# Attention scores in two stacked f32r matmuls per head: new K and Q operand tiles, their PSUM evictions and their semaphore counts

A Trainium2 kernel in raw Bass, reviewed for correctness before it was run.

## The reference

~~~python
import numpy as np
import jax
import jax.numpy as jnp
def _softmax(x, axis=-1):
    return jax.nn.softmax(x, axis=axis)
def _gelu(x):
    return jax.nn.gelu(x, approximate=True)
def _silu(x):
    return jax.nn.silu(x)
def _sigmoid(x):
    return jax.nn.sigmoid(x)
def _layernorm(x, axis=-1, eps=1e-05):
    m = jnp.mean(x, axis=axis, keepdims=True)
    v = jnp.var(x, axis=axis, keepdims=True)
    return (x - m) / jnp.sqrt(v + eps)
def _scatter_add(tgt, idx, src, axis=0):
    return tgt.at[idx].add(src)
def _segment_sum(src, seg, n):
    return jax.ops.segment_sum(src, seg, n)
kernel_name = 'mk_cond_resid_d2_seqx_r2_36115d'
def setup_inputs(seed: int=0):
    np.random.seed(seed)
    _w = jnp.asarray
    def _rec_inputs():
        import jax
        import jax.numpy as jnp
        _rk = jax.random.key(seed)
        x = -7.109e-05 + 0.9999 * jax.random.normal(jax.random.fold_in(_rk, 1), (32, 128, 1024), jnp.float32)
        _lenS = 128 - jax.random.randint(jax.random.fold_in(_rk, 7), (32,), 0, max(1, 128 // 4) + 1, jnp.int32)
        _lenS2 = 128 - jax.random.randint(jax.random.fold_in(_rk, 8), (32,), 0, max(1, 128 // 4) + 1, jnp.int32)
        itok_B_1_198 = jax.random.randint(jax.random.fold_in(_rk, 11), (32,), 1, 199, jnp.int32)
        cond_1 = jax.random.uniform(jax.random.fold_in(_rk, 12), (32, 1), jnp.float32, 0.0, 1.37214)
        return (x, itok_B_1_198, cond_1)
    x, itok_B_1_198, cond_1 = _rec_inputs()
    def _L0_cond_setup():
        import jax, jax.numpy as jnp
        import numpy as np
        B, C, T = (128, 128, 1024)
        S, D = (200, 128)
        key = jax.random.key(seed)
        k1, k2, k3 = jax.random.split(key, 3)
        x = jax.random.normal(k1, (B, C, T), dtype=jnp.float32)
        conditions = jax.random.randint(k2, (B,), 0, S, dtype=jnp.int64)
        weights = jax.random.normal(k3, (S, C, D), dtype=jnp.float32) / jnp.sqrt(jnp.float32(C))
        return {'x': x, 'conditions': conditions, 'weights': weights}
    _L0_cond_all = _L0_cond_setup()
    _L0_cond_in = {k: v for k, v in _L0_cond_all.items() if k in ('weights',)}
    del _L0_cond_all
    def _L1_cond_setup():
        import jax, jax.numpy as jnp
        import numpy as np
        B, S, D_MODEL, NHEAD = (4, 1024, 1024, 16)
        HEAD_DIM = D_MODEL // NHEAD
        key = jax.random.key(seed)
        ks = jax.random.split(key, 6)
        scale = 1.0 / np.sqrt(D_MODEL)
        return {'hidden_states': jax.random.normal(ks[0], (B, S, D_MODEL), dtype=jnp.float32), 'attention_precision': jax.random.uniform(ks[1], (B, 1, 1), dtype=jnp.float32, minval=0.5, maxval=2.0), 'Wq': jax.random.normal(ks[2], (D_MODEL, D_MODEL), dtype=jnp.float32) * scale, 'Wk': jax.random.normal(ks[3], (D_MODEL, D_MODEL), dtype=jnp.float32) * scale, 'Wv': jax.random.normal(ks[4], (D_MODEL, D_MODEL), dtype=jnp.float32) * scale, 'Wo': jax.random.normal(ks[5], (D_MODEL, D_MODEL), dtype=jnp.float32) * scale}
    _L1_cond_all = _L1_cond_setup()
    _L1_cond_in = {k: v for k, v in _L1_cond_all.items() if k in ('Wq', 'Wk', 'Wv', 'Wo')}
    del _L1_cond_all
    return {'x': x, 'itok_B_1_198': itok_B_1_198, 'cond_1': cond_1, 'L0_cond_weights': _L0_cond_in['weights'], 'L1_cond_Wq': _L1_cond_in['Wq'], 'L1_cond_Wk': _L1_cond_in['Wk'], 'L1_cond_Wv': _L1_cond_in['Wv'], 'L1_cond_Wo': _L1_cond_in['Wo']}
def reference(x, itok_B_1_198, cond_1, L0_cond_weights, L1_cond_Wq, L1_cond_Wk, L1_cond_Wv, L1_cond_Wo):
    import jax
    import jax.numpy as jnp
    def _L0_cond_ref(x, conditions, weights):
        import jax, jax.numpy as jnp
        import numpy as np
        B, C, T = (128, 128, 1024)
        S, D = (200, 128)
        w = weights[conditions]
        return jnp.einsum('bct,bcd->bdt', x, w)
    def _L1_cond_ref(hidden_states, attention_precision, Wq, Wk, Wv, Wo):
        import jax, jax.numpy as jnp
        import numpy as np
        B, S, D_MODEL, NHEAD = (4, 1024, 1024, 16)
        HEAD_DIM = D_MODEL // NHEAD
        b, s, _ = hidden_states.shape
        def proj(x, W):
            y = jnp.einsum('bsd,ed->bse', x, W)
            return y.reshape(b, s, NHEAD, HEAD_DIM).transpose(0, 2, 1, 3)
        q = proj(hidden_states, Wq)
        k = proj(hidden_states, Wk)
        v = proj(hidden_states, Wv)
        beta = jnp.minimum(attention_precision, 4.0)[:, None]
        q = q * beta
        scores = jnp.einsum('bhqd,bhkd->bhqk', q, k) / np.sqrt(HEAD_DIM)
        causal = jnp.tril(jnp.ones((s, s), dtype=bool))
        scores = jnp.where(causal, scores, jnp.finfo(scores.dtype).min)
        attn = jax.nn.softmax(scores, axis=-1)
        out = jnp.einsum('bhqk,bhkd->bhqd', attn, v)
        out = out.transpose(0, 2, 1, 3).reshape(b, s, D_MODEL)
        return jnp.einsum('bsd,ed->bse', out, Wo)
    x = x + _L0_cond_ref(x, itok_B_1_198, L0_cond_weights)
    x = x + _L1_cond_ref(x, cond_1[:, None, :], L1_cond_Wq, L1_cond_Wk, L1_cond_Wv, L1_cond_Wo)
    return x
_drawn_inputs = setup_inputs
def setup_inputs(seed=0):
    import zlib
    import numpy as np
    out = dict(_drawn_inputs(seed))
    spreads = {}
    factors = {}
    for name, (base, spread) in spreads.items():
        noise = np.random.default_rng([zlib.crc32(name.encode()), seed]).standard_normal(out[name].shape)
        drawn = base * np.exp(spread * noise) if base else spread * noise
        out[name] = jnp.asarray(drawn.astype(out[name].dtype))
    for name, factor in factors.items():
        out[name] = (out[name] * factor).astype(out[name].dtype)
    return out
~~~

## The kernel before

This version passed the check below.

Parts that the change does not touch are left out, as marked.

~~~python
from contextlib import ExitStack
import numpy as np
import concourse.bass as bass
from concourse import mybir
B, S, D, H, HD = 32, 128, 1024, 16, 64
GB = 4
NG = B // GB
T = GB * S
DC = D // 128
NC = 4
NW = 200
NEG = -3.0e38
NGRP = 2 * NG
STEPS = 64
PAIR = 28
NP = B // 2
T_SEV = 64
T_ATT = T_SEV + PAIR * (NP - 2)
T_END = T_ATT + NGRP * STEPS
N_OUT = GB * 2
T_PAIR = T_END + N_OUT * DC
NPAIR = (NG - 1) * GB // 2
T_OUT = T_PAIR + NPAIR * PAIR
TICK = 4
T_START = -14
GROUP = (7, 0, 1, 2, 3, 4, 5, 6, 6, 7, 0, 1, 2, 3, 4, 5)
# ... lines 27 to 33 left out
def cond_attention(nc, x, idx, cond, w0, wq, wk, wv, wo, mask_d, ident_d, out):
    f32, f32r, i32 = mybir.dt.float32, mybir.dt.float32r, mybir.dt.int32
    ACT, ALU, AX = mybir.ActivationFunctionType, mybir.AluOpType, mybir.AxisListType.X
    pe, act, dve, pool, sp = nc.tensor, nc.scalar, nc.vector, nc.gpsimd, nc.sync
    x1_d = nc.dram_tensor("x1_scratch", [B, 128, D], f32).ap()
    xth_d = nc.dram_tensor("xth_scratch", [NG, 128, DC * T], f32).ap()
    xtl_d = nc.dram_tensor("xtl_scratch", [NG, 128, DC * T], f32).ap()
    v_d = nc.dram_tensor("v_scratch", [2, NG, 128, GB * 512], f32).ap()
    wh_d = nc.dram_tensor("wh_scratch", [4, 128, DC * 512], f32).ap()
    wl_d = nc.dram_tensor("wl_scratch", [4, 128, DC * 512], f32).ap()
    at_d = nc.dram_tensor("at_scratch", [NG, 128, DC * T], f32).ap()
    woh_d = nc.dram_tensor("woh_scratch", [8, 128, 4 * 512], f32).ap()
    wol_d = nc.dram_tensor("wol_scratch", [8, 128, 4 * 512], f32).ap()
    with ExitStack() as ctx:
        def sb(name, shape, dt=f32, where=ctx):
            return where.enter_context(nc.sbuf_tensor("t_" + name, shape, dt))
        def pb(name):
            return ctx.enter_context(nc.psum_tensor("p_" + name, [128, 512], f32))
        def sem(name):
            return ctx.enter_context(nc.semaphore(name))
# ... lines 54 to 59 left out
        XH = [sb("XH0", [128, DC, T], f32r)]
        XL = [sb("XL0", [128, DC, T], f32r)]
        WSH, WSL = [None] * 7, [None] * 7
# ... lines 63 to 65 left out
        with ExitStack() as early:
            for n in range(3):
                slot(n, early)
            with nc.sbuf_tensor("t_W0a", [128, DC, 512], f32) as tile:
                W0 = [tile]
            slot(3, early)
        WH, WL = [], []
# ... lines 73 to 75 left out
        with ExitStack() as early:
            slot(4, early)
            with nc.sbuf_tensor("t_W0b", [128, DC, 512], f32) as tile:
# ... lines 79 to 84 left out
        with nc.sbuf_tensor("t_Y1", [128, DC, 256], f32) as tile:
            Y1 = tile
        with nc.sbuf_tensor("t_VV0", [128, GB, 8, 128], f32r) as tile:
            VV = [tile]
        VH = [sb("VH0", [128, GB, 512], f32r)]
        with nc.sbuf_tensor("t_R1", [128, 2, D], f32) as tile:
            R1 = tile
        VL = [sb("VL0", [128, GB, 512], f32r)]
        with ExitStack() as early:
            SH = sb("SH", [128, 4, 512], f32r, early)
            SL = sb("SL", [128, 4, 512], f32r, early)
        with ExitStack() as early:
            BH = sb("BH", [128, 4, 512], f32r, early)
            BL = sb("BL", [128, 4, 512], f32r, early)
        with nc.sbuf_tensor("t_VV1", [128, GB, 8, 128], f32r) as tile:
# ... lines 100 to 102 left out
        with ExitStack() as early:
            XR = sb("XR", [128, DC, 256], f32, early)
            with nc.sbuf_tensor("t_TS1", [128, 4, 512], f32) as tile:
                TS = [None, tile]
            GA = sb("GA", [128, 3, 512], f32, early)
            SUM = sb("SUM", [128, 3, 512], f32, early)
            VR = sb("VR", [128, 4, 512], f32, early)
            with nc.sbuf_tensor("t_TS0", [128, 4, 512], f32) as tile:
                TS[0] = tile
            PR = [sb(f"PR{n}", [128, 512], f32, early) for n in range(2)]
            PRH = sb("PRH", [128, 512], f32r, early)
            TT = sb("TT", [128, 2, DC, 32], f32, early)
            XT = [sb(f"XT{n}", [128, D], f32, early) for n in range(3)]
# ... lines 116 to 118 left out
            wh = sb("wh", [128, 128], f32r, early)
            wl = sb("wl", [128, 128], f32r, early)
        with nc.sbuf_tensor("t_VX", [128, GB, 512], f32) as tile:
            VX = tile
        WEH = sb("WEH", [128, 4, 512], f32r)
        with nc.sbuf_tensor("t_TB", [128, 4, 8, 32], f32) as tile:
            TB = tile
            with nc.sbuf_tensor("t_PT2", [128, GB, 256], f32) as tile:
                PT2 = tile
        WEL = sb("WEL", [128, 4, 512], f32r)
        PT = sb("PT", [128, GB, 256])
        xr = [sb(f"xr{n}", [128, D]) for n in range(2)]
        PP = sb("PP", [128, GB, 2, 128])
        with nc.sbuf_tensor("t_LATE", [128, 4, 512], f32) as tile:
            LATE = tile
        KH = sb("KH", [128, GB, 256], f32r)
        KL = sb("KL", [128, GB, 256], f32r)
        QH = sb("QH", [128, T], f32r)
        QL = sb("QL", [128, T], f32r)
        with nc.sbuf_tensor("t_PS", [128, 8, 2, 128], f32r) as tile:
            PS = tile
        PTH = sb("PTH", [128, GB, 256], f32r)
        PTL = sb("PTL", [128, GB, 256], f32r)
        AT = sb("AT", [128, 2, 2, 128])
        AC = sb("AC", [128, 2, 2, 128])
        with nc.sbuf_tensor("t_WR", [128, 2, 512], f32) as tile:
            WR = tile
        OH = sb("OH", [128, 512], f32r)
        OL = sb("OL", [128, 512], f32r)
        PJ = [pb(f"PJ{n}") for n in range(3)]
        SC = [pb("SC0"), pb("SC1")]
        PV2 = ctx.enter_context(nc.psum_tensor("p_PV", [128, 2, 512], f32))
        PV = [PV2[:, 0, :], PV2[:, 1, :]]
        LP = pb("LP")
# ... lines 153 to 317 left out
        for j in range(NGRP):
            t0 = T_ATT + STEPS * j
            for c in range(NC):
# ... lines 321 to 339 left out
                for k in range(2):
                    P = 2 * n + k
# ... lines 342 to 376 left out
        O_PLACE = (0, 1, 2, 3, 0, 1, 3, 2)
# ... lines 378 to 426 left out
        XHP, XLP = ([t[:].rearrange("p d t -> p (d t)").rearrange("p (b d t) -> p b d t", b=2, d=DC) for t in ts] for ts in (XH, XL))
# ... lines 428 to 448 left out
        T_PLACE = (0, 1, 3, 2)
        T_SLOT = (4, 3, 1, 5)
        def raw_x(p, b, k):
            return XR[:, 4 * k:4 * k + 4, b * 128:(b + 1) * 128]
        ACT_MOVES = ((0, 5, 7), (0, 5, 7))
# ... lines 454 to 476 left out
        def wait_x_free(engine, bb):
# ... lines 478 to 484 left out
            if turned_by_dve(bb - 2):
                engine.wait_ge(dve_X, 2 * (bb - 2) + 2)
        def x_sum(i):
            return (four(SUM[:, 0, :]), four(SUM[:, 1, :]), raw_x(0, 1, 0), four(SUM[:, 2, :]))[i]
        S_ORDER = (1, 2, 0, 3)
# ... lines 490 to 510 left out
            return flat[:, 1024 * n:1024 * n + 1024].rearrange("p (d e) -> p d e", d=DC)
        def x_at_(j):
            return j % 2 if j < NG else (j + 1) % 2
        OPERAND = (0, 4, 1, 5, 3, 2, 6)
        def batches(q):
            b0 = GB * GROUP[NG + 1 + q // 2] + 2 * (q % 2)
            return b0, b0 + 1
        def operand(q, i):
            if q % 2:
                halves = XH[1][:, i, :], XL[1][:, i, :]
            elif i < 4:
                halves = VH[1][:, i, :], VL[1][:, i, :]
            elif i < 6:
                halves = tuple(t[:, 2 * (i - 4):2 * (i - 4) + 2, :].rearrange("p u s -> p (u s)") for t in (PTH, PTL))
            else:
                halves = QH[:], QL[:]
            return tuple(four(h) for h in halves)
        def turned(n):
            return TB[:] if n < 58 else WR[:].rearrange("p a (b c) -> p (a b) c", b=2).rearrange("p j (u q) -> p j u q", u=8)
        def p_tile(n):
            return PT if n % 2 == 0 else PT2 if n < 58 else xr[1][:].rearrange("p (i q) -> p i q", i=4)
        def v_high(tile, u):
            return tile[:, u].rearrange("p (a b) (c e) -> p a (b c) e", b=2, c=2)[:, :, 0:4:3, :]
        def v_low(tile, u):
            return tile[:, u].rearrange("p (a b) (c e) -> p a (b c) e", b=2, c=2)[:, :, 1:3, :]
        def by_heads(rows):
            return rows.rearrange("p (a b e) -> p a b e", a=4, b=2)
        def p_half(P, low):
            u = 4 * (P % 2)
            return PS[:, u:u + 4, low, :].rearrange("p u (i q) -> p u i q", i=4)
        def p_raw(P):
# ... lines 542 to 577 left out
            return wo_tile(k)[low].bitcast(f32).rearrange("p d e -> p (d e)")
        def qk_piece(m):
            if m < 16:
                return PR[m % 2][:], PRH[:], PR[m % 2][:].bitcast(f32r)
            return xr[m % 2][:, 0:512], OH[:], OL[:]
        def y_piece(y):
            return xr[0][:].rearrange("p (d s) -> p d s", d=DC)
        def loads_of(j):
            return sum(x_at_(k) == x_at_(j) for k in range(1, j + 1) if k != NG)
        def pe_wait_bank(kind, item):
            old = before[kind, item]
            if old is None:
                return
            kind, i = old
            if kind == "q":
                pe.wait_ge(dve_q, i + 1)
            elif kind == "k":
                pe.wait_ge(dve_k, 2 * i + 2)
            elif kind == "v":
                pe.wait_ge(act_v, i + 1)
            else:
                pe.wait_ge(dve_out, i + 1)
        def three(bank, lh, ll, rh, rl, first, last, goes_on=False):
            pe.matmul(bank, lh, rh, start=first, stop=False, skip_group_check=goes_on)
            pe.matmul(bank, lh, rl, start=False, stop=False, skip_group_check=goes_on)
            return pe.matmul(bank, ll, rh, start=False, stop=last, skip_group_check=goes_on)
        def pe_plain_v(n, d):
            half, b = divmod(n, GB)
            if d == 0:
                pe_wait_bank("v", n)
            if b == 0:
                pe.wait_ge(dve_w, 8 * half + d + 1)
            if half == 0 and d % 4 == 0:
                pe.wait_ge(dve_X, 2 * b + d // 4 + 1)
            wh_, wl_ = wv_tile(8 * half + d)
            mm = three(PJ[bank_of["v", n]][:], x_place(XHP, b, d), x_place(XLP, b, d), wh_, wl_, d == 0, d == DC - 1)
            if d == DC - 1:
                mm.then_inc(pe_v, 1)
        def pe_step(kind, item, d):
            if kind == "v":
# ... lines 618 to 643 left out
            if d == DC - 1 and kind == "q":
                mm.then_inc(pe_q, 1)
            elif d == DC - 1:
                mm.then_inc(pe_k, 1)
        def pe_v_wait(p, i):
            k = p - 2
            if i in (0, 2, 5):
                pe.wait_ge(dve_X, 4 * p + {0: 1, 2: 2, 5: 4}[i])
            else:
                pe.wait_ge(dve_S, 4 * k + {1: 1, 3: 2, 4: 3, 6: 4}[i])
# ... lines 654 to 663 left out
                pe.wait_ge(dve_g, 5 * k + {3: 1, 5: 2, 6: 3}[i])
            if k == 0 and i in (1, 3, 4, 5):
                pe.wait_ge(dve_TL, 16)
        def pe_v_step(p, i, d):
            if d == 0:
                pe_v_wait(p, i)
            lh, ll = v_operand(p, i)
            mm = three(v_bank(p, i)[:], lh[:, d], ll[:, d], WSH[i][:, d, :], WSL[i][:, d, :], i in (0, 1, 4) and d == 0, d == 3, i in (2, 3, 5, 6))
            if d == 3:
                mm.then_inc(pe_P, 1)
        def pe_scores(U):
            n, u = divmod(U, GB)
            cols = slice(u * 128, (u + 1) * 128)
            if u == 0:
                pe.wait_ge(dve_k, 2 * n + 2)
            if U == 0:
                pe.wait_ge(act_v, 2 * GB + NP - 2)
                pe.wait_ge(dve_g, 5 * (NP - 2))
            z = u // 2
            three(SC[z][:, 256 * (u % 2):256 * (u % 2) + 256], QH[:, cols], QL[:, cols], KH[:, u, :], KL[:, u, :], True, True).then_inc(pe_sc, 1)
        def pe_values(U):
            n, u, z = U // GB, U % GB, U % 2
            j, c = divmod(n, NC)
            P = U // 2
            if z == 0:
                pe.wait_ge(pool_pt, P + 1)
                if c == 0:
                    pe.wait_ge(pool_vl, GB * j + u + 2)
                if P:
                    pe.wait_ge(dve_M, 2 * P)
            for h in range(2):
                moving = PS[:, 2 * u + h].rearrange("p a q -> p (a q)")
                mm = pe.matmul(PV2[:, z, 256 * h:256 * h + 256], VV[j % 2][:, u, 2 * c + h, :], moving, start=True, stop=True)
            mm.then_inc(pe_pv, 1)
        def pe_l0_a(bb, h):
            bank = l0_bank(bb, h)
            if bb < GB:
                pe.wait_ge(pool_wl, bb + 1)
                pe.wait_ge(dve_xl, 2 * bb + h + 1)
                if l0_bank_before(bb, h):
                    pe.wait_ge(dve_X, l0_bank_before(bb, h))
            else:
                if h == 0:
# ... lines 707 to 710 left out
                else:
                    pe.wait_ge(dve_X, l0_bank_before(bb, h))
                    if bb > GB and h == 1:
                        pe.wait_ge(dve_XR, raw_done(dve, bb - 1, 1))
            three(bank[:], wh[:], wl[:], xh[h][:], xl[h][:], True, True).then_inc(pe_a, 1)
        def pe_l0_b(bb, h):
            bank = l0_bank(bb, h)
# ... lines 718 to 720 left out
            for k in range(4):
                tt = h * 4 + k
                mm = pe.transpose(bank[:, k * 128:(k + 1) * 128], x_tile(bb)[:, tt * 128:(tt + 1) * 128], ident[:])
            mm.then_inc(pe_b, 1)
        def pe_out_step(tick):
            if tick < T_END * TICK or tick >= T_PAIR * TICK or tick % TICK:
# ... lines 727 to 739 left out
            if d == DC - 1:
                mm.then_inc(pe_o, 1)
        def pe_product(q, i):
            bank = p_bank(q, i)
# ... lines 744 to 757 left out
            for d in range(4):
                mm = three(bank[:], lh[:, d], ll[:, d], rh[:, d], rl[:, d], i in (0, 1, 4) and d == 0, d == 3, i in (2, 3, 5, 6))
            mm.then_inc(pe_R, 1)
        def pe_zeros(n):
            pe.wait_ge(pool_z, 1)
# ... lines 763 to 823 left out
        def act_sum_high(p, i):
# ... lines 825 to 828 left out
            else:
                act.wait_ge(pe_P, 7 * (k - 1) + (1, 3, 4, 6)[i] + 1)
            act.activation(four(SH[:, s, :]), x_sum(s), ACT.Copy).then_inc(act_S, 1)
        def act_v_out(n):
            if n < 2 * GB:
# ... lines 834 to 839 left out
            if n >= 4:
                act.wait_ge(s_V[n % 4], 16 * (n // 4))
            act.activation(v_slot(n), bank[:], ACT.Copy).then_inc(act_v, 1)
        def act_load_wo(k, low):
            act.wait_ge(pe_k, 64)
            act.dma_start(wo_half(k, low), (woh_d, wol_d)[low][k]).then_inc(l_O[k], 16)
        def act_program():
            for tick in range(T_START * TICK, (T_OUT + 4) * TICK):
                for bb in l0_wh(tick):
                    act.wait_ge(pool_wi, bb + 1)
                    if bb:
                        act.wait_ge(pe_a, 2 * bb)
                    act.activation(wh[:], wr[bb % 4][:], ACT.Copy).then_inc(act_wh, 1)
                for bb, h in l0_xh(tick):
                    act_x_halves(bb, h)
                for bb, h in l0_x1(tick):
                    act.wait_ge(pe_a, 2 * bb + h + 1)
                    act.activation(x_tile(bb)[:, h * 512:(h + 1) * 512], l0_bank(bb, h)[:], ACT.Copy).then_inc(act_x1, 1)
                for p in r_at(tick):
                    k = p - 2
# ... lines 860 to 862 left out
                    else:
                        act.wait_ge(dve_TL, 16)
                    act.activation(GA[:, 0, :], v_bank(p, 0)[:], ACT.Copy).then_inc(act_r, 1)
                for bb, h in l0_X(tick):
                    act_X_half(bb, h)
                for bb, h in l0_move(tick):
# ... lines 869 to 871 left out
                    for i, j in moves(bb, h, act):
                        act.activation(move_to(bb, i, j), move_from(i, j), ACT.Copy).then_inc(act_XR, 1)
                for bb, h in x_high(tick):
                    act_x_high(bb, h)
# ... lines 876 to 879 left out
                for j, u in v_split(tick):
# ... lines 881 to 883 left out
                    else:
                        act.wait_ge(pe_pv, 16 * (j - 1))
                    act.activation(v_high(VV[j % 2], u), by_heads(VX[:, u, :]), ACT.Copy).then_inc(act_vh, 1)
                for wi in w_high(tick):
                    act.wait_ge(l_wv[wv_load(wi)], 16 if wi < DC else 32)
                    act.activation(wv_tile(wi)[0], W0[wi // 8][:, wi % 8, :], ACT.Copy).then_inc(act_w, 1)
                for c, i in T_high(tick):
                    act.wait_ge(dve_T, 4 * c + i + 1)
                    act.wait_ge(dve_w, 16)
                    act.activation(WSH[T_SLOT[i]][:, c, :], raw_wv(c)[T_PLACE[i]], ACT.Copy).then_inc(act_T, 1)
                for m in p_split(tick):
                    raw, high, low = qk_piece(m)
                    act.wait_ge(l_p[m % 2], 16 * (m // 2 + 1))
                    if m:
                        act.wait_ge(s_p, 32 * m)
                    act.activation(high, raw, ACT.Copy).then_inc(act_p, 1)
                for n in kh_ev(tick):
                    act.wait_ge(pe_k, n + 1)
                    if n:
                        act.wait_ge(pe_sc, 4 * n)
                    else:
                        act.wait_ge(pool_z, 3)
                    pj = PJ[bank_of["k", n]][:].rearrange("p (b s) -> p b s", b=GB)
                    for h in range(2):
                        r = slice(64 * h, 64 * h + 64)
                        act.activation(KH[r, :, 128 * h:128 * h + 128], pj[r], ACT.Copy).then_inc(act_k, 1)
                for n in q_ev(tick):
                    act.wait_ge(pe_q, n + 1)
                    if n:
                        act.wait_ge(pe_sc, 4 * n)
                    else:
                        for z in range(3):
                            act.wait_ge(s_x1[z], 16 * x1_stores(z))
                    act.activation(QH[:], PJ[bank_of["q", n]][:], ACT.Copy).then_inc(act_q, 1)
                for U in exp_at(tick):
                    u = U % GB
                    act.wait_ge(dve_m, U + 1)
                    for h in range(2):
                        act.activation(PP[:, u, h, :], PP[:, u, h, :], ACT.Exp, bias=st[:, 0, u, h:h + 1],
                                       scale=1.0, accum_out=st[:, 1, u, h:h + 1]).then_inc(act_e, 1)
                for k, low in O_fetch(tick):
                    if k >= 4:
                        act_load_wo(k, low)
                for P in half_at(tick):
                    n = P // 2
                    act.wait_ge(l_P, 160 * (n + 1))
                    if n:
                        act.wait_ge(pe_pv, 4 * n)
                    act.activation(p_half(P, 0), p_raw(P), ACT.Copy).then_inc(act_pt, 1)
                for P in other_at(tick):
                    k = P % 2
                    act.wait_ge(pe_pv, 2 * P + 2)
                    if P >= 2:
                        act.wait_ge(pool_at, P - 1)
                    act.activation(AC[0:64, k], PV2[64:128, :, 0:128], ACT.Copy).then_inc(act_c, 1)
                    act.activation(AC[64:128, k], PV2[0:64, :, 256:384], ACT.Copy).then_inc(act_c, 1)
                for y in y_high(tick):
                    act.wait_ge(l_y, 16 * (y + 1))
                    act.wait_ge(pe_k, 4 * (NGRP - 1))
                    act.activation(XH[1][:, :, y * 128:(y + 1) * 128], y_piece(y), ACT.Copy).then_inc(act_Y, 1)
                for c, k in O_split(tick):
                    m = 8 * c + k
# ... lines 946 to 951 left out
                    else:
                        act.wait_ge(s_p, 32 * 32)
                    act.activation(OH[:], wo_rows(O_PLACE[k]), ACT.Copy).then_inc(act_O, 1)
                for q, i in A_high(tick):
                    if i < 3:
# ... lines 957 to 963 left out
                    else:
                        act.wait_ge(pe_pv, 4 * 64)
                    act.activation(operand(q, i)[0], raw_operand(q, i), ACT.Copy).then_inc(act_A, 1)
                for q in f_at(tick):
                    act.wait_ge(pe_R, 7 * q + 1)
# ... lines 969 to 971 left out
                    else:
                        act.wait_ge(s_at[0], 16 * 64)
                    act.activation(LATE[:, 0, :], p_bank(q, 0)[:], ACT.Copy).then_inc(act_f, 1)
        def dve_turn(P):
            n, k = divmod(P, 2)
# ... lines 977 to 1002 left out
        def dve_gather(p, i):
# ... lines 1004 to 1006 left out
            if i == 0:
                dve.wait_ge(act_r, k + 1)
                if k:
                    dve.wait_ge(dve_g, 5 * k)
                dve.tensor_tensor(GA[:, 1, :], bank, GA[:, 0, :], ALU.add).then_inc(dve_g, 1)
            elif i == 1:
                dve.tensor_tensor(GA[:, 2, :], bank, GA[:, 0, :], ALU.add).then_inc(dve_g, 1)
            else:
                n = 2 * GB + 4 * k + i - 1
                if i == 2:
                    dve.wait_ge(dve_g, 5 * k + 2)
                dve.wait_ge(s_V[n % 4], 16 * (n // 4))
                dve.tensor_tensor(v_slot(n), bank, GA[:, (2, 0, 1)[i - 2], :], ALU.add).then_inc(dve_g, 1)
        def dve_program():
            dve.wait_ge(l_ix, 16)
# ... lines 1022 to 1026 left out
            for tick in range(T_START * TICK, (T_OUT + 4) * TICK):
# ... lines 1028 to 1030 left out
                for bb, h in l0_xl(tick):
                    if bb >= GB:
                        continue
                    dve.wait_ge(act_xh, 2 * bb + h + 1)
                    dve.tensor_tensor(xl[h][:], x_tile(bb)[:, h * 512:(h + 1) * 512], xh[h][:].bitcast(f32), ALU.subtract).then_inc(dve_xl, 1)
                for p, i in g_at(tick):
                    dve_gather(p, i)
# ... lines 1038 to 1054 left out
                for bb, h in x_low(tick):
                    p, b = divmod(bb, 2)
                    dve.wait_ge(act_X, 2 * bb + h + 1)
                    chunks = slice(h * 4, h * 4 + 4)
                    dve.tensor_tensor(x_place(XLP, bb, chunks), raw_x(p, b, h), x_place(XHP, bb, chunks).bitcast(f32), ALU.subtract).then_inc(dve_X, 1)
                for p, i in S_low(tick):
                    s = S_ORDER[i]
                    dve.wait_ge(act_S, 4 * (p - 2) + i + 1)
                    dve.tensor_tensor(four(SL[:, s, :]), x_sum(s), four(SH[:, s, :]).bitcast(f32), ALU.subtract).then_inc(dve_S, 1)
                for wi in w_low(tick):
                    high, low = wv_tile(wi)
                    dve.wait_ge(act_w, wi + 1)
                    dve.tensor_tensor(low, W0[wi // 8][:, wi % 8, :], high.bitcast(f32), ALU.subtract).then_inc(dve_w, 1)
                for c, i in T_add(tick):
                    left, right = ((1, 0), (3, 1), (3, 0), (2, 3))[i]
                    raw = raw_wv(c)
                    if i:
                        dve.wait_ge(dve_T, 4 * c + i)
                    else:
                        dve.wait_ge(l_T[c % 2], 64 * (c // 2 + 1))
                    dve.tensor_tensor(raw[T_PLACE[i]], raw[left], raw[right], ALU.subtract).then_inc(dve_T, 1)
                for c, i in T_low(tick):
                    dve.wait_ge(act_T, 4 * c + i + 1)
                    high, low = WSH[T_SLOT[i]][:, c, :], WSL[T_SLOT[i]][:, c, :]
                    dve.tensor_tensor(low, raw_wv(c)[T_PLACE[i]], high.bitcast(f32), ALU.subtract).then_inc(dve_TL, 1)
                for m in p_split(tick - TICK):
                    raw, high, low = qk_piece(m)
                    dve.wait_ge(act_p, m + 1)
                    dve.tensor_tensor(low, raw, high.bitcast(f32), ALU.subtract).then_inc(dve_p, 1)
                for n in kl_ev(tick):
                    pj = PJ[bank_of["k", n]][:].rearrange("p (b s) -> p b s", b=GB)
                    for h in range(2):
                        r, k = slice(64 * h, 64 * h + 64), slice(128 * h, 128 * h + 128)
                        dve.wait_ge(act_k, 2 * n + h + 1)
                        dve.tensor_tensor(KL[r, :, k], pj[r], KH[r, :, k].bitcast(f32), ALU.subtract).then_inc(dve_k, 1)
                for n in ql_ev(tick):
                    dve.wait_ge(act_q, n + 1)
                    dve.tensor_tensor(QL[:], PJ[bank_of["q", n]][:], QH[:].bitcast(f32), ALU.subtract).then_inc(dve_q, 1)
                for U in mask_at(tick):
                    n, u = divmod(U, GB)
                    bb = GROUP[n // NC] * GB + u
                    if n and u == 0:
                        dve.wait_ge(dve_t, 2 * n)
                    dve.wait_ge(pe_sc, GB * n + 2 * (u // 2) + 2)
                    if U == 0:
                        dve.wait_ge(l_mask, 16)
                        dve.wait_ge(dve_beta, 1)
                    dve.scalar_tensor_tensor(
                        out=PP[:, u], in0=SC[u // 2][:, 256 * (u % 2):256 * (u % 2) + 256].rearrange("p (h k) -> p h k", h=2), scalar=beta[:, bb:bb + 1],
                        in1=mask[:].unsqueeze(1).to_broadcast([128, 2, 128]), op0=ALU.mult, op1=ALU.add).then_inc(dve_s, 1)
                for U in mask_at(tick):
                    u = U % GB
                    dve.wait_ge(dve_s, U + 1)
                    dve.tensor_reduce(st[:, 0, u, :], PP[:, u], AX, ALU.max, negate=True).then_inc(dve_m, 1)
                for P in recip_at(tick):
                    u = 2 * (P % 2)
# ... lines 1111 to 1114 left out
                for P in own_at(tick):
                    k = P % 2
                    dve.wait_ge(act_c, 2 * P + 2)
                    if P >= 2 * (4 * NGRP - 1):
                        dve.wait_ge(pe_sc, GB * 64)
                    elif P >= 2:
                        dve.wait_ge(s_at[k], 16 * (P // 2))
# ... lines 1122 to 1125 left out
                for c, k in O_split(tick - TICK):
                    m = 8 * c + k
                    dve.wait_ge(act_O, m + 1)
                    if m:
                        dve.wait_ge(dve_O, m)
                    dve.tensor_tensor(OL[:], wo_rows(O_PLACE[k]), OH[:].bitcast(f32), ALU.subtract).then_inc(dve_O, 1)
                for q, i in A_low(tick):
                    dve.wait_ge(act_A, 7 * q + i + 1)
                    ah, al = operand(q, i)
                    dve.tensor_tensor(al, raw_operand(q, i), ah.bitcast(f32), ALU.subtract).then_inc(dve_A, 1)
                for q, i in c_at(tick):
                    dve.wait_ge(pe_R, 7 * q + i + 2)
                    bank = p_bank(q, i + 1)[:]
                    if i == 0:
# ... lines 1140 to 1142 left out
                        else:
                            dve.wait_ge(s_at[1], 16 * 64)
                        dve.tensor_tensor(LATE[:, 1, :], bank, LATE[:, 0, :], ALU.add).then_inc(dve_c, 1)
                    elif i == 2:
                        if q == 0:
                            dve.wait_ge(s_out[2], 32)
                        dve.tensor_tensor(LATE[:, 2, :], bank, LATE[:, 0, :], ALU.add).then_inc(dve_c, 1)
                    else:
                        b, half = {1: (0, 0), 3: (1, 1), 4: (1, 0), 5: (0, 1)}[i]
                        if i == 1:
                            dve.wait_ge(l_xp[q % 2], 32 * (q // 2 + 1))
                        else:
                            dve.wait_ge(pool_x, 3 * q + {3: 3, 4: 1, 5: 2}[i])
                        dve.tensor_tensor(x1_half(q, b, half), bank, x1_half(q, b, half), ALU.add).then_inc(dve_c, 1)
                if T_END * TICK <= tick < T_PAIR * TICK and tick % (DC * TICK) == DC * TICK - 1:
                    o = (tick - T_END * TICK) // (DC * TICK)
                    dve.wait_ge(pe_o, o + 1)
                    dve.wait_ge(l_x1[o % 4], 16 * (o // 4 + 1))
                    dve.tensor_tensor(out_tile(o), PJ[bank_of["o", o]][:], out_tile(o), ALU.add).then_inc(dve_out, 1)
        def pool_x_sum(p, i):
            k = p - 2
# ... lines 1164 to 1171 left out
            elif i == 1:
                pool.wait_ge(pool_Z, 4 * k + 1)
                pool.tensor_tensor(x_sum(1), x_sum(0), a11, ALU.subtract).then_inc(pool_Z, 1)
            elif i == 2:
                pool.wait_ge(pool_Z, 4 * k + 2)
                if turned_by_dve(2 * p + 1):
                    pool.wait_ge(dve_X, 4 * p + 3)
                pool.tensor_tensor(x_sum(2), a11, a21, ALU.subtract).then_inc(pool_Z, 1)
            else:
                if k:
                    pool.wait_ge(dve_S, 4 * (k - 1) + 4)
                pool.tensor_tensor(x_sum(3), a12, x_sum(1), ALU.subtract).then_inc(pool_Z, 1)
        def pool_program():
            pool.memset(PRH[:].bitcast(f32), 0.0).then_inc(pool_z, 1)
            for tick in range(T_START * TICK, (T_OUT + 4) * TICK):
                if tick == (T_ATT - 20) * TICK:
                    pool.wait_ge(pe_b, products_turned(B, -1))
                    pool.wait_ge(dve_tt, half_turns(B, -1))
                    pool.wait_ge(s_p, 32 * 16)
                    for z in range(3):
                        pool.wait_ge(s_x1[z], 16 * x1_stores(z))
                    pool.memset(KH[:].bitcast(f32), 0.0).then_inc(pool_z, 1)
                    pool.memset(KL[:].bitcast(f32), 0.0).then_inc(pool_z, 1)
                if tick == (T_ATT - 8) * TICK:
                    pool.wait_ge(dve_S, 4 * (NP - 2))
                    pool.memset(PT[:], 0.0).then_inc(pool_z, 1)
                    pool.wait_ge(dve_g, 5 * (NP - 2))
                    pool.memset(PT2[:], 0.0).then_inc(pool_z, 1)
                if tick == (T_END - 76) * TICK:
                    pool.wait_ge(dve_O, 32)
                    pool.memset(xr[1][:], 0.0).then_inc(pool_z, 1)
                for bb in l0_wi(tick):
                    pool.wait_ge(l_w0[bb % 4], 16 * (bb // 4 + 1))
                    if bb == 0:
                        pool.wait_ge(l_ident, 16)
                    pool.tensor_tensor(wr[bb % 4][:], wr[bb % 4][:], ident[:], ALU.add).then_inc(pool_wi, 1)
                for bb in l0_wl(tick):
                    pool.wait_ge(act_wh, bb + 1)
                    pool.tensor_tensor(wl[:], wr[bb % 4][:], wh[:].bitcast(f32), ALU.subtract).then_inc(pool_wl, 1)
                for bb, h in l0_xl(tick):
                    if bb < GB:
                        continue
                    pool.wait_ge(act_xh, 2 * bb + h + 1)
                    pool.tensor_tensor(xl[h][:], x_tile(bb)[:, h * 512:(h + 1) * 512], xh[h][:].bitcast(f32), ALU.subtract).then_inc(pool_xl, 1)
                for p, i in Z_add(tick):
                    pool_x_sum(p, i)
                for j, u in v_split(tick):
                    pool.wait_ge(act_vh, GB * j + u + 1)
                    pool.tensor_tensor(v_low(VV[j % 2], u), by_heads(VX[:, u, :]), v_high(VV[j % 2], u).bitcast(f32), ALU.subtract).then_inc(pool_vl, 1)
                for P in norm_at(tick):
                    u = 2 * (P % 2)
# ... lines 1223 to 1226 left out
                for P in ptl_at(tick):
                    pool.wait_ge(act_pt, P + 1)
                    pool.tensor_tensor(p_half(P, 1), p_raw(P), p_half(P, 0).bitcast(f32), ALU.subtract).then_inc(pool_pt, 1)
                for P in at_at(tick):
                    pool.wait_ge(dve_M, 2 * P + 2)
                    pool.tensor_tensor(at_tile(P), at_tile(P), AC[:, P % 2], ALU.add).then_inc(pool_at, 1)
                for y in y_low(tick):
                    cols = slice(y * 128, (y + 1) * 128)
                    pool.wait_ge(act_Y, y + 1)
                    pool.tensor_tensor(XL[1][:, :, cols], y_piece(y), XH[1][:, :, cols].bitcast(f32), ALU.subtract).then_inc(pool_Y, 1)
                for c, k in O_add(tick):
                    left, right = ((1, 0), (3, 1), (3, 0), (2, 3))[k - 4]
                    pool.wait_ge(dve_O, 8 * c + 4)
                    if k > 4:
                        pool.wait_ge(pool_T, 4 * c + k - 4)
                    pool.tensor_tensor(wo_rows(O_PLACE[k]), wo_rows(left), wo_rows(right), ALU.subtract).then_inc(pool_T, 1)
                for q, i in S_add(tick):
                    (a11, a21), (a12, a22) = ([y_half(q, k)[:, :, b, :] for b in range(2)] for k in range(2))
# ... lines 1245 to 1252 left out
                    elif i == 1:
                        pool.wait_ge(pool_S, 4 * q + 1)
                        pool.tensor_tensor(sums(1), sums(0), a11, ALU.subtract).then_inc(pool_S, 1)
                    elif i == 2:
                        pool.wait_ge(pool_S, 4 * q + 2)
                        pool.tensor_tensor(a21, a11, a21, ALU.subtract).then_inc(pool_S, 1)
                    else:
                        if q == 0:
                            pool.wait_ge(pool_at, 2 * 64)
                        pool.tensor_tensor(sums(3), a12, sums(1), ALU.subtract).then_inc(pool_S, 1)
                for q, i in x_at(tick):
                    b, half = ((1, 0), (0, 1), (1, 1))[i]
# ... lines 1265 to 1551 left out
_OUT = ((B, S, D), "float32")
def kernel(x, itok_B_1_198, cond_1, L0_cond_weights, L1_cond_Wq, L1_cond_Wk, L1_cond_Wv, L1_cond_Wo):
# ... lines 1554 to 1570 left out
    args = [nc.dram_tensor(n, a.shape, mybir.dt.from_np(a.dtype), kind="ExternalInput").ap() for n, a in arrays.items()]
    out = nc.dram_tensor("out", _OUT[0], mybir.dt.from_np(np.dtype(_OUT[1])), kind="ExternalOutput").ap()
# ... lines 1573 to 1576 left out
~~~

## The change

The scores need qh·kh + qh·kl + ql·kh per head. The old form used block-diagonal K tiles that were half zeros and three 256-column matmuls. The new form stacks the K high and low parts of one head on the two partition halves of `KM[h]`, and holds q high on both halves of `QD[h]` and q low over zeros in `QZ[h]`. Two 128-column matmuls per head then give the same three terms, in the same 12 KiB per partition. ScalarE writes the high parts and the duplicate, VectorE writes the low parts, and the zero halves of `QZ` are set once by GpSimd.

~~~diff
--- before.py
+++ after.py
@@ -130,12 +130,11 @@
         xr = [sb(f"xr{n}", [128, D]) for n in range(2)]
         PP = sb("PP", [128, GB, 2, 128])
         with nc.sbuf_tensor("t_LATE", [128, 4, 512], f32) as tile:
             LATE = tile
-        KH = sb("KH", [128, GB, 256], f32r)
-        KL = sb("KL", [128, GB, 256], f32r)
-        QH = sb("QH", [128, T], f32r)
-        QL = sb("QL", [128, T], f32r)
+        KM = [sb(f"KM{h}", [128, T], f32r) for h in range(2)]
+        QD = [sb(f"QD{h}", [128, T], f32r) for h in range(2)]
+        QZ = [sb(f"QZ{h}", [128, T], f32r) for h in range(2)]
         with nc.sbuf_tensor("t_PS", [128, 8, 2, 128], f32r) as tile:
             PS = tile
         PTH = sb("PTH", [128, GB, 256], f32r)
         PTL = sb("PTL", [128, GB, 256], f32r)
@@ -522,9 +521,9 @@
                 halves = VH[1][:, i, :], VL[1][:, i, :]
             elif i < 6:
                 halves = tuple(t[:, 2 * (i - 4):2 * (i - 4) + 2, :].rearrange("p u s -> p (u s)") for t in (PTH, PTL))
             else:
-                halves = QH[:], QL[:]
+                halves = QZ[0][:], QZ[1][:]
             return tuple(four(h) for h in halves)
         def turned(n):
             return TB[:] if n < 58 else WR[:].rearrange("p a (b c) -> p (a b) c", b=2).rearrange("p j (u q) -> p j u q", u=8)
         def p_tile(n):
@@ -589,9 +588,10 @@
             if old is None:
                 return
             kind, i = old
             if kind == "q":
-                pe.wait_ge(dve_q, i + 1)
+                pe.wait_ge(dve_q, 2 * i + 2)
+                pe.wait_ge(act_q, 4 * i + 4)
             elif kind == "k":
                 pe.wait_ge(dve_k, 2 * i + 2)
             elif kind == "v":
                 pe.wait_ge(act_v, i + 1)
@@ -675,13 +675,18 @@
             n, u = divmod(U, GB)
             cols = slice(u * 128, (u + 1) * 128)
             if u == 0:
                 pe.wait_ge(dve_k, 2 * n + 2)
+                pe.wait_ge(dve_q, 2 * n + 2)
+                pe.wait_ge(act_q, 4 * n + 4)
             if U == 0:
                 pe.wait_ge(act_v, 2 * GB + NP - 2)
                 pe.wait_ge(dve_g, 5 * (NP - 2))
-            z = u // 2
-            three(SC[z][:, 256 * (u % 2):256 * (u % 2) + 256], QH[:, cols], QL[:, cols], KH[:, u, :], KL[:, u, :], True, True).then_inc(pe_sc, 1)
+            for h in range(2):
+                bank = SC[u // 2][:, 256 * (u % 2) + 128 * h:256 * (u % 2) + 128 * h + 128]
+                pe.matmul(bank, QD[h][:, cols], KM[h][:, cols], start=True, stop=False)
+                mm = pe.matmul(bank, QZ[h][:, cols], KM[h][:, cols], start=False, stop=True)
+            mm.then_inc(pe_sc, 1)
         def pe_values(U):
             n, u, z = U // GB, U % GB, U % 2
             j, c = divmod(n, NC)
             P = U // 2
@@ -901,21 +906,28 @@
                     act.wait_ge(pe_k, n + 1)
                     if n:
                         act.wait_ge(pe_sc, 4 * n)
                     else:
-                        act.wait_ge(pool_z, 3)
-                    pj = PJ[bank_of["k", n]][:].rearrange("p (b s) -> p b s", b=GB)
+                        act.wait_ge(s_p, 32 * 16)
+                        act.wait_ge(dve_X, 2 * B)
                     for h in range(2):
                         r = slice(64 * h, 64 * h + 64)
-                        act.activation(KH[r, :, 128 * h:128 * h + 128], pj[r], ACT.Copy).then_inc(act_k, 1)
+                        act.activation(KM[h][r], PJ[bank_of["k", n]][r, :], ACT.Copy).then_inc(act_k, 1)
                 for n in q_ev(tick):
                     act.wait_ge(pe_q, n + 1)
                     if n:
                         act.wait_ge(pe_sc, 4 * n)
                     else:
                         for z in range(3):
                             act.wait_ge(s_x1[z], 16 * x1_stores(z))
-                    act.activation(QH[:], PJ[bank_of["q", n]][:], ACT.Copy).then_inc(act_q, 1)
+                        act.wait_ge(s_p, 32 * 16)
+                        act.wait_ge(dve_X, 2 * B)
+                    for h in range(2):
+                        r = slice(64 * h, 64 * h + 64)
+                        act.activation(QD[h][r], PJ[bank_of["q", n]][r, :], ACT.Copy).then_inc(act_q, 1)
+                    for h in range(2):
+                        r, other = slice(64 * h, 64 * h + 64), slice(64 - 64 * h, 128 - 64 * h)
+                        act.activation(QD[h][other], PJ[bank_of["q", n]][r, :], ACT.Copy).then_inc(act_q, 1)
                 for U in exp_at(tick):
                     u = U % GB
                     act.wait_ge(dve_m, U + 1)
                     for h in range(2):
@@ -1081,16 +1093,19 @@
                     raw, high, low = qk_piece(m)
                     dve.wait_ge(act_p, m + 1)
                     dve.tensor_tensor(low, raw, high.bitcast(f32), ALU.subtract).then_inc(dve_p, 1)
                 for n in kl_ev(tick):
-                    pj = PJ[bank_of["k", n]][:].rearrange("p (b s) -> p b s", b=GB)
                     for h in range(2):
-                        r, k = slice(64 * h, 64 * h + 64), slice(128 * h, 128 * h + 128)
+                        r, other = slice(64 * h, 64 * h + 64), slice(64 - 64 * h, 128 - 64 * h)
                         dve.wait_ge(act_k, 2 * n + h + 1)
-                        dve.tensor_tensor(KL[r, :, k], pj[r], KH[r, :, k].bitcast(f32), ALU.subtract).then_inc(dve_k, 1)
+                        dve.tensor_tensor(KM[h][other], PJ[bank_of["k", n]][r, :], KM[h][r].bitcast(f32), ALU.subtract).then_inc(dve_k, 1)
                 for n in ql_ev(tick):
-                    dve.wait_ge(act_q, n + 1)
-                    dve.tensor_tensor(QL[:], PJ[bank_of["q", n]][:], QH[:].bitcast(f32), ALU.subtract).then_inc(dve_q, 1)
+                    if n == 0:
+                        dve.wait_ge(pool_z, 3)
+                    for h in range(2):
+                        r = slice(64 * h, 64 * h + 64)
+                        dve.wait_ge(act_q, 4 * n + h + 1)
+                        dve.tensor_tensor(QZ[h][r], PJ[bank_of["q", n]][r, :], QD[h][r].bitcast(f32), ALU.subtract).then_inc(dve_q, 1)
                 for U in mask_at(tick):
                     n, u = divmod(U, GB)
                     bb = GROUP[n // NC] * GB + u
                     if n and u == 0:
@@ -1189,10 +1204,10 @@
                     pool.wait_ge(dve_tt, half_turns(B, -1))
                     pool.wait_ge(s_p, 32 * 16)
                     for z in range(3):
                         pool.wait_ge(s_x1[z], 16 * x1_stores(z))
-                    pool.memset(KH[:].bitcast(f32), 0.0).then_inc(pool_z, 1)
-                    pool.memset(KL[:].bitcast(f32), 0.0).then_inc(pool_z, 1)
+                    pool.memset(QZ[0][:].bitcast(f32), 0.0).then_inc(pool_z, 1)
+                    pool.memset(QZ[1][:].bitcast(f32), 0.0).then_inc(pool_z, 1)
                 if tick == (T_ATT - 8) * TICK:
                     pool.wait_ge(dve_S, 4 * (NP - 2))
                     pool.memset(PT[:], 0.0).then_inc(pool_z, 1)
                     pool.wait_ge(dve_g, 5 * (NP - 2))
~~~

## The check

The check is the build for the chip, then a run in the instruction-level simulator with its race detector on. The run must end, and the outputs must be finite and agree with the reference within bounds. The ways it can end:

A. it passes
B. a data race: two accesses to the same memory (SBUF, PSUM or DRAM) that nothing orders, a PSUM bank conflict among them
C. a semaphore race: a wait that different increments can meet, or an increment or clear that is not ordered with a wait and can change what the wait sees
D. deadlock or hang: instructions wait on each other for ever, whether the build finds the cycle, the simulator stops, or the run times out
E. NaN or inf turns up in an output or on the way
F. wrong values: finite, but they differ from the reference by more than the check allows
G. a read of memory that was never written or still holds another tile's data, or an access out of bounds
H. the build refuses the kernel: no space, an operand or instruction that the hardware rules do not allow, or a check of the builder such as low-precision accumulation
I. the chip stops the program with an error

## The review, before the run

**PSUM bank of q, ScalarE against VectorE (least trusted).** For each n, four ScalarE copies read `PJ[bank_of["q", n]]`:
- #1 reads partitions 0–63.
- #2 reads 64–127.
- #3 reads 0–63 again, for `QD[0][other]`.
- #4 reads 64–127 again.

VectorE reads 0–63 after `act_q >= 4n+1` and 64–127 after `4n+2`. Nothing makes copy #3 wait for VectorE's first subtract, or copy #4 for its second. VectorE does not wait for `4n+4` either.

Using the Trainium skill's cycle table (VectorE: DVE Perf Modes), a 512-column copy takes about (172+512)/1.2 = 570 ns on ScalarE and (120+512)/0.96 = 658 ns on VectorE. If VectorE starts at once, its first subtract runs from about 570 to 1228 ns, while copy #3 starts near 1140. Its second runs from about 1228 to 1886, while copy #4 starts near 1710. A moderate VectorE delay lengthens the overlap. This recurs for 64 values of n.

The Trainium skill's PSUM page says two engines on one bank and 32-partition quadrant collide even when both only read.

The old code had no such pair. `QL` waited for the single whole-tile `QH` copy. The K path lets VectorE read 0–63 while ScalarE reads 64–127, which are different quadrants. `own_at` waits for `act_c, 2 * P + 2` before the next VectorE step. The new K path keeps its clean order, since each half is read once by ScalarE and then by VectorE.

**Bank release to PE.** `pe_wait_bank` for "q" waits for `dve_q, 2 * i + 2` and `act_q, 4 * i + 4`, which covers all six readers. For "k", `dve_k, 2 * i + 2` implies both ScalarE copies. Safe.

**Counts.** Per n there are 4 `act_q`, 2 `dve_q`, 2 `act_k`, 2 `dve_k`, and 4 `pe_sc` (one per U, on the last matmul). `pe_scores` waits for `2n+2`, `2n+2` and `4n+4`. All match.

**Reuse across n.** ScalarE waits for `pe_sc, 4 * n` before rewriting `KM` and `QD`. VectorE inherits that through `act_k` and `act_q`. Safe.

**Aliasing with early tiles.** Offsets from the shared base, in KiB:
- `KM0` 32–34 lies on `PRH`; `s_p, 32 * 16` covers its stores.
- `KM1` 34–36 lies on `TT`; `dve_X, 2 * B` comes after every move out of it.
- `QD` 36–40 lies on `XT0`; `s_x1` and `dve_X` cover it.
- `QZ` 40–44 lies on `XT1`; the pool's waits on `pe_b`, `dve_tt` and `s_x1` cover it.

`PP` on `PR0`/`PR1` stays ordered, because the `s_p` wait reaches VectorE through `act_k` and `pe_sc`.

**Late aliases.** `LATE` now covers `KM` and `QD`. Operand 6 uses `QZ`, which has the old `QH`/`QL` addresses. The final uses follow `pe_sc, GB * 64`, `pe_pv, 4 * 64` or the last products, after every score. Safe.

**Zero halves.** VectorE waits for `pool_z, 3` at n = 0 (`PRH`, `QZ0`, `QZ1`), and PE inherits that through `dve_q`. Nothing rewrites `QZ[h][other]` during attention. No uninitialised read.

**Deadlock.** The first group is 7, so q and k of n = 0 already need batch 31, and the added `dve_X, 64` asks for nothing later. The pool's memset block does not depend on the VectorE step that waits for it. Safe.

**Accumulation.** Each head's group in `SC` closes before the next `start=True` clears the bank's bits, so no open partial sum is lost. Columns `256*(u%2)+128*h` match the `(h k)` view in `mask_at`.

**Numerics and shapes.** `QD·KM` gives qh·kh + qh·kl, and `QZ·KM` gives ql·kh + 0·kl. The terms are the same as before. The VectorE subtract has both inputs on the same start partition and only its output crosses halves.

**Remaining doubt.** The data are correct whichever order the q reads take, so the outcome rests on whether the detector counts two reads of one PSUM bank and quadrant as a conflict.

A 0.34, B 0.54, C 0.01, D 0.02, E 0.01, F 0.02, G 0.02, H 0.03, I 0.01

Forecast: B

## The result

The version failed with a data race.

~~~text
PsumBankConflict: PSUM bank conflict (core 0): DVE READ(p_PJ2) and the earlier Activation READ(p_PJ2) both use PSUM bank 2, partitions 0-31, and nothing orders them: the earlier instruction is Activation instruction #460 and engine DVE is only synchronized with Activation instructions through #458. Two engines may not access one 2048-byte PSUM bank within the same 32-partition quadrant at the same time, reads included and whether or not their bytes overlap (here partitions 0-63 on Activation and 0-63 on DVE): the bank is one single-ported RAM per partition and the hardware does not arbitrate. On trn2 the NEFF runs to completion and NRT reports TRAINIUM_NC_ERROR_TYPE_PSUM_COLLISION (NRT_EXEC_COMPLETED_WITH_ERR, code 1004), a colliding read can return corrupted data and a colliding Activation or DVE write is mostly dropped; measured for every pairing of a PE write, an Activation read or write and a DVE read or write in one block, clean across quadrants and across banks. Order the two with a semaphore wait, or put them on different banks. (neuron-cc's scheduler fences such pairs, in a pass concourse does not run; Tile serializes the accesses to each PSUM bank.)
Prior Instruction I-9769 : ACT Activation out=[dt.float32r@t_QD0_set+32768:[[512, 64], [1, 512]]] in=[dt.float32@p_PJ2_set:[[512, 64], [1, 512]], 0, 1, 0] func=ActivationFunctionType.Copy  update:S[q_high]++1
Current Instruction I-5305 : DVE TensorTensor wait:S[q_high]>=1 out=[dt.float32r@t_QZ0_set:[[512, 64], [1, 512]]] in=[dt.float32@p_PJ2_set:[[512, 64], [1, 512]], dt.float32@t_QD0_set:[[512, 64], [1, 512]]] op=AluOpType.subtract  update:S[q_low]++1
~~~

## The repair

A later version passed the same check. Against the failing version:

~~~diff
--- before.py
+++ after.py
@@ -918,20 +918,19 @@
                         act.wait_ge(pe_sc, 4 * n)
                     else:
                         for z in range(3):
                             act.wait_ge(s_x1[z], 16 * x1_stores(z))
                         act.wait_ge(s_p, 32 * 16)
                         act.wait_ge(dve_X, 2 * B)
                     for h in range(2):
                         r = slice(64 * h, 64 * h + 64)
                         act.activation(QD[h][r], PJ[bank_of["q", n]][r, :], ACT.Copy).then_inc(act_q, 1)
-                    for h in range(2):
-                        r, other = slice(64 * h, 64 * h + 64), slice(64 - 64 * h, 128 - 64 * h)
+                        other = slice(64 - 64 * h, 128 - 64 * h)
                         act.activation(QD[h][other], PJ[bank_of["q", n]][r, :], ACT.Copy).then_inc(act_q, 1)
                 for U in exp_at(tick):
                     u = U % GB
                     act.wait_ge(dve_m, U + 1)
                     for h in range(2):
                         act.activation(PP[:, u, h, :], PP[:, u, h, :], ACT.Exp, bias=st[:, 0, u, h:h + 1],
                                        scale=1.0, accum_out=st[:, 1, u, h:h + 1]).then_inc(act_e, 1)
                 for k, low in O_fetch(tick):
                     if k >= 4:
@@ -1097,19 +1096,19 @@
                     for h in range(2):
                         r, other = slice(64 * h, 64 * h + 64), slice(64 - 64 * h, 128 - 64 * h)
                         dve.wait_ge(act_k, 2 * n + h + 1)
                         dve.tensor_tensor(KM[h][other], PJ[bank_of["k", n]][r, :], KM[h][r].bitcast(f32), ALU.subtract).then_inc(dve_k, 1)
                 for n in ql_ev(tick):
                     if n == 0:
                         dve.wait_ge(pool_z, 3)
                     for h in range(2):
                         r = slice(64 * h, 64 * h + 64)
-                        dve.wait_ge(act_q, 4 * n + h + 1)
+                        dve.wait_ge(act_q, 4 * n + 2 * h + 2)
                         dve.tensor_tensor(QZ[h][r], PJ[bank_of["q", n]][r, :], QD[h][r].bitcast(f32), ALU.subtract).then_inc(dve_q, 1)
                 for U in mask_at(tick):
                     n, u = divmod(U, GB)
                     bb = GROUP[n // NC] * GB + u
                     if n and u == 0:
                         dve.wait_ge(dve_t, 2 * n)
                     dve.wait_ge(pe_sc, GB * n + 2 * (u // 2) + 2)
                     if U == 0:
                         dve.wait_ge(l_mask, 16)
~~~

## Which parts matter

Each of these was run through the same check:

- only the part of the repair at lines 927 to 928 (from `for h in range(2):`) of the failing version: failed with a data race, as before
- only the part of the repair at lines 1106 to 1106 (from `dve.wait_ge(act_q, 4 * n + h + 1)`) of the failing version: failed with a data race, as before

## Why

**The lines.** ScalarE reads the q bank four times per n, in two loops. The first loop copies each half in place with `act.activation(QD[h][r], PJ[bank_of["q", n]][r, :], ACT.Copy)`. The second loop reads the same halves again for `QD[h][other]`. The bank reads are therefore:

- copy 1: partitions 0–63, into `QD[0][r]`
- copy 2: partitions 64–127, into `QD[1][r]`
- copy 3: partitions 0–63 again, into `QD[0][other]`
- copy 4: partitions 64–127 again, into `QD[1][other]`

VectorE reads the same bank after `dve.wait_ge(act_q, 4 * n + h + 1)`. For h = 0 that wait is met by copy 1 alone. It covers the data dependency, because the one ScalarE result that the subtract needs is `QD[0][r]`. It says nothing about copy 3, which reads the same bank and the same partitions.

**How the message comes about.** The VectorE instruction waits for `S[q_high]>=1`. The value 1 is 4·0 + 0 + 1, so this is n = 0, h = 0. The ScalarE instruction writes `t_QD0_set+32768`, and 32768 / 512 = 64, so it writes partitions 64–127 of `QD[0]`. That is copy 3. VectorE is synchronized through #458, which is copy 1; #459 is copy 2 and #460 is copy 3. Both accesses cover partitions 0–63 of `p_PJ2`, and no wait lies between them in either direction.

By the same lines, the h = 1 subtract waits for 4n + 2 and is unordered with copy 4. The run reports only the first pair.

**The repair.** It has two parts, and both are needed.

- The reorder puts both reads of one half next to each other. Copies 1 and 2 now read 0–63, and copies 3 and 4 read 64–127.
- The new wait, `dve.wait_ge(act_q, 4 * n + 2 * h + 2)`, asks for 4n + 2 at h = 0 and 4n + 4 at h = 1. Each value means that both ScalarE reads of that half are complete.

After the repair, the h = 0 subtract can still overlap copies 3 and 4, but those read other quadrants.

The runs of single parts agree with this arithmetic.

- Reorder alone: h = 0 still waits for 4n + 1, and copy 2 now reads 0–63 unordered. h = 1 waits for 4n + 2, before copy 3 has written `QD[1][r]`, so a read-after-write race would be added.
- Wait alone: h = 0 waits for 4n + 2, which in the old order means copies 1 and 2. Copy 3 is still unordered.

Both runs failed with a data race. Their messages are not printed, so which pair each reported is not settled.

This is a cure, because completion semaphores now order every same-quadrant pair of a ScalarE read and a VectorE read of the q bank. PE's release of the bank needed no change: `pe.wait_ge(dve_q, 2 * i + 2)` and `pe.wait_ge(act_q, 4 * i + 4)` already cover all six readers.

With the old copy order kept, waiting for 4n + 3 + h should also order the pairs, at the price of a later first subtract (not run).

## On a chip

It should show where the two reads overlap in time: the Trainium skill's PSUM page reports a ScalarE read against a VectorE read on one bank and quadrant raising `PSUM_COLLISION` (status 1004), with colliding readers mostly getting wrong data. The wait for `4 * n + h + 1` does not rule out that overlap at any n, but this kernel was not run on a chip.

## The review in hindsight

The review named the failing pair and the right letter. The deciding step was listing the four ScalarE reads by partition range and comparing them with the semaphore value of each VectorE wait: "Nothing makes copy #3 wait for VectorE's first subtract, or copy #4 for its second." The message names exactly copy 3 against the first subtract, on partitions 0–63.

There are two flaws. "The data are correct whichever order the q reads take" holds for one read before the other, but the PSUM page that the review relied on says that overlapping reads mostly return wrong data. The review left that out of its closing doubt.

The 0.34 on a pass rested on whether two reads count as a conflict. The page already gave that rule for the chip, and the run showed that the detector applies it.

The K path, judged clean because each half is read once by ScalarE and then by VectorE, is unchanged in the version that passed.

## What to carry to other kernels

When an eviction from PSUM gains an extra copy on one engine, list every access to the bank by engine, partition quadrant and semaphore value, reads included. A wait that covers the data an instruction needs may still leave a later read of the same bank and quadrant by the other engine unordered. If the waits count a sequence of copies, check the order of the copies and the wait values against each other: here either part of the repair alone still failed.
